# A change to a kernel

A Trainium2 kernel in raw Bass. Each change is traced through the code before it is run; then its result is given, and at the end why.

## The inputs

From the reference program:

~~~python
kernel_name = 'mk_gnn_resnorm_d1_gnn_r64_4a1ac7'
_drawn_inputs = setup_inputs
def setup_inputs(seed: int=0):
    np.random.seed(seed)
    _w = jnp.asarray
    def _rec_inputs():
        import jax
        import jax.numpy as jnp
        _gk = jax.random.key(seed)
        x = -0.0006008 + 1.001 * jax.random.normal(jax.random.fold_in(_gk, 1), (100000, 256), jnp.float32)
        src = jax.random.randint(jax.random.fold_in(_gk, 2), (25000,), 0, 100000, jnp.int32)
        dst = jnp.minimum((100000 * jax.random.uniform(jax.random.fold_in(_gk, 3), (25000,)) ** 2.0).astype(jnp.int32), 99999)
        _o = jnp.argsort(dst, stable=True)
        src = src[_o]
        dst = dst[_o]
        return (x, src, dst)
    x, src, dst = _rec_inputs()
    def _L0_gnn_setup():
        import jax, jax.numpy as jnp
        import numpy as np
        N, E, D = (10000, 5000, 256)
        key = jax.random.key(seed)
        k1, k2, k3, k4 = jax.random.split(key, 4)
        x = jax.random.normal(k1, (N, D), dtype=jnp.float32)
        edge_index = jax.random.randint(k2, (2, E), 0, N, dtype=jnp.int64)
        s = 1.0 / np.sqrt(D)
        w1 = jax.random.uniform(k3, (D, D), dtype=jnp.float32, minval=-s, maxval=s)
        b1 = jnp.zeros((D,), dtype=jnp.float32)
        w2 = jax.random.uniform(k4, (D, D), dtype=jnp.float32, minval=-s, maxval=s)
        b2 = jnp.zeros((D,), dtype=jnp.float32)
        return {'x': x, 'edge_index': edge_index, 'w1': w1, 'b1': b1, 'w2': w2, 'b2': b2}
    _L0_gnn_all = _L0_gnn_setup()
    _L0_gnn_in = {k: v for k, v in _L0_gnn_all.items() if k in ('w1', 'b1', 'w2', 'b2')}
    del _L0_gnn_all
    return {'x': x, 'src': src, 'dst': dst, 'L0_gnn_w1': _L0_gnn_in['w1'], 'L0_gnn_b1': _L0_gnn_in['b1'], 'L0_gnn_w2': _L0_gnn_in['w2'], 'L0_gnn_b2': _L0_gnn_in['b2']}
def setup_inputs(seed=0):
    import zlib
    import numpy as np
    out = dict(_drawn_inputs(seed))
    spreads = {'L0_gnn_b1': (0.0, 0.1), 'L0_gnn_b2': (0.0, 0.1)}
    factors = {}
    for name, (base, spread) in spreads.items():
        noise = np.random.default_rng([zlib.crc32(name.encode()), seed]).standard_normal(out[name].shape)
        drawn = base * np.exp(spread * noise) if base else spread * noise
        out[name] = jnp.asarray(drawn.astype(out[name].dtype))
    for name, factor in factors.items():
        out[name] = (out[name] * factor).astype(out[name].dtype)
    return out
~~~

## The kernel

This version passes the check below. Parts that the changes do not touch are left out, as marked.

~~~python
from contextlib import ExitStack
import concourse.bass as bass
from concourse import mybir
P = 128
ALU = mybir.AluOpType
ACT = mybir.ActivationFunctionType
F32 = mybir.dt.float32
F32R = mybir.dt.float32r
BF16 = mybir.dt.bfloat16
F16 = mybir.dt.float16
I32 = mybir.dt.int32
U = 6
class Step:
    def __init__(self, turn, k):
        self.turn, self.k = turn, k
    def plus(self, n):
        return Step(self.turn, self.k + n)
    def slot(self, slots):
        return self.k % slots
    def within(self, groups):
        return not isinstance(self.turn, int) or 0 <= self.k < groups
    def has(self, n):
        if isinstance(self.turn, int):
            return self.k >= n
        assert U + self.k >= n, "not so in the loop's first turn"
        return True
    def loops(self):
        return not isinstance(self.turn, int)
    def last(self, groups):
        return isinstance(self.turn, int) and self.k == groups - 1
    def times(self, per, more=0):
        return self.turn * (U * per) + (self.k * per + more)
    def visits(self, slots, per):
        return self.turn * (U // slots * per) + (self.k // slots + 1) * per
def steps(engine, body, groups, ahead, behind):
    turns = (groups - ahead) // U
    for n in range(-ahead, U):
        body(Step(0, n))
    with engine.Fori(1, turns) as turn:
        for k in range(U):
            body(Step(turn, k))
    for n in range(turns * U, groups + behind):
        body(Step(0, n))
def gnn_kernel(nc, x, src, dst, w1, b1, w2, b2, out):
    N, D = x.shape
    E, = src.shape
    KD = D // P
    J = 4
    ROWS = J * P
    EG = -(-E // ROWS)
    EP = EG * ROWS
    ET = EG * J
    NG = -(-N // ROWS)
    TAIL = (N - (NG - 1) * ROWS) // J
    NC = NG * J
    QE = 2 * P
    Q = EP // QE
    SHIFT_P, SHIFT_G = 2, 9
    DIGIT = 8
# ... lines 60 to 70 stand in the diff
        def sem(name):
# ... lines 72 to 81 stand in the diff
        b1c = sb("b1c", [P, KD])
        b2row = sb("b2row", [P, D])
        b2parts = sb("b2parts", [P, D], F32R)
        ones = sb("ones", [P, P], F32R)
        onesf = sb("onesf", [P, P])
        below = sb("below", [P, P])
        ident = sb("ident", [P, P])
        b2zero = sb("b2zero", [P, D])
        b2high = sb("b2high", [P, D], F32R)
        onesc = onesf[:, 0:1]
        eps = sb("eps", [P, 1])
# ... lines 93 to 120 stand in the diff
        group_sum = sb("group_sum", [P, NG])
        dst_now = sb("dst_now", [P, NX, J], I32)
        row_now = sb("row_now", [P, 3, J], I32)
        onesg = sb("onesg", [P, NG])
        onese = sb("onese", [P, ET])
        group_scan = sb("group_scan", [P, NG])
        base = sb("base", [P, NG])
        rowf = sb("rowf", [P, NG, J])
        row_idx = sb("row_idx", [P, NC], I32)
        xs = sb("xs", [P, NX, J, D])
# ... lines 131 to 137 left out
        onep, onec = sb("onep", [P, NO, J, P], BF16), sb("onec", [P, NO, J, NC], BF16)
        ys = sb("ys", [P, NY, J, D])
# ... lines 140 to 142 left out
        def over(ring, shape, dt, at=0):
            size = 1
            for n in shape:
                size *= n
            flat = ring[:].rearrange("p " + "abc"[:len(ring.shape) - 1].replace("", " ").strip() + " -> p ("
                                     + "abc"[:len(ring.shape) - 1].replace("", " ").strip() + ")").bitcast(dt)
            names = "abcd"[:len(shape)].replace("", " ").strip()
# ... lines 150 to 157 stand in the diff
        hid_ps = ps("hid_ps", [P, KD, ROWS])
        out_ps = ps("out_ps", [P, J, D])
# ... lines 160 to 198 stand in the diff
        n_agg = [sem(f"n_agg{n}") for n in range(NA)]
        n_xa, n_turned, n_high, n_xt = sem("n_xa"), sem("n_turned"), sem("n_high"), sem("n_xt")
        n_layer1, n_relu, n_hh, n_hl, n_layer2 = (
            sem("n_layer1"), sem("n_relu"), sem("n_hh"), sem("n_hl"), sem("n_layer2"))
        n_y, n_nmean, n_sq, n_std, n_rstd, n_out = (
            sem("n_y"), sem("n_nmean"), sem("n_sq"), sem("n_std"), sem("n_rstd"), sem("n_out"))
        n_stored = [sem(f"n_stored{n}") for n in range(NY)]
# ... lines 206 to 208 left out
        out_groups = out[0:(NG - 1) * ROWS, :].rearrange("(g p j) d -> g p j d", p=P, j=J)
        x_tail = x[N - full:N, :].rearrange("(p j) d -> p j d", j=J)
# ... lines 211 to 216 stand in the diff
        def group(view, step):
            i = step.times(1)
            return view[i] if isinstance(i, int) else view[bass.ds(i, 1)].rearrange("a p j d -> p (a j) d")
# ... lines 220 to 240 stand in the diff
            def edges(i):
                if i.has(0) and i.within(EG):
                    if i.has(NM):
                        sp.wait_ge(e_scan, i.times(KD, KD * (1 - NM)))
# ... lines 245 to 247 left out
                    sp.dma_start(same[:, n, :], row.broadcast_to([P, ROWS])).then_inc(e_same[n], 16)
                m = i.plus(-NM)
                if m.has(0) and m.within(EG):
                    sp.wait_ge(e_agg, m.times(1, 1))
                    sp.dma_start(group(agg_groups, m), ys[:, m.slot(NY), :, :]).then_inc(e_stored[m.slot(NY)], 16)
            steps(sp, edges, EG, 1, NM)
            def nodes(i):
                if i.has(0) and i.within(NG):
                    n = i.slot(NX)
                    if i.has(NX):
                        sp.wait_ge(n_y, i.times(1, 1 - NX))
                    elif i.k == 0:
                        sp.wait_ge(e_turned, EG)
                    if i.last(NG):
                        sp.dma_start(xs[0:TAIL, n, :, :], x_tail).then_inc(n_x[n], 16)
                    else:
                        sp.dma_start(xs[:, n, :, :], group(x_groups, i)).then_inc(n_x[n], 16)
                m = i.plus(-NX)
                if m.has(0) and m.within(NG):
                    sp.wait_ge(n_out, m.times(1, 1))
                    if m.last(NG):
                        sp.dma_start(out_tail, ys[0:TAIL, m.slot(NY), :, :]).then_inc(n_stored[m.slot(NY)], 16)
                    else:
                        sp.dma_start(group(out_groups, m), ys[:, m.slot(NY), :, :]).then_inc(n_stored[m.slot(NY)], 16)
            steps(sp, nodes, NG, 1, NX)
            for n in range(NY):
# ... lines 274 to 282 stand in the diff
            pool.memset(onese[:], 1.0)
            pool.memset(ident[:], 0.0)
            pool.memset(carry_col[:], 0.0)
            pool.memset(carry_scan[:], 0.0)
            pool.memset(b2zero[:], 0.0)
            pool.iota(iota_i[:], pattern=[[1, max(NC, HOT)]], base=0, channel_multiplier=0)
# ... lines 289 to 296 stand in the diff
            pool.affine_select(out=below[:], in_=onesf[:], compare_op=ALU.is_gt, fill=0.0, base=0,
                               pattern=[[1, P]], channel_multiplier=-1)
            pool.tensor_copy(iota_c[:], iota_i[:, 0:NC])
            pool.tensor_copy(iota_p[:], iota_i[:, 0:P])
            pool.tensor_copy(edge_q[:], edge_qi[:]).then_inc(s_iota, 1)
# ... lines 302 to 307 stand in the diff
                    n = i.slot(NX)
# ... lines 309 to 315 stand in the diff
                        pool.indirect_dma_start(
                            xs[:, n, j, :], None, x,
                            bass.IndirectOffsetOnAxis(ap=dst_now[:, n, j:j + 1], axis=0)).then_inc(e_x[n], 16)
            steps(pool, edges, EG, 1, 0)
            pool.wait_ge(t_rows, 1)
            for n in range(NY):
                pool.wait_ge(e_stored[n], 16 * len(range(n, EG, NY)))
            def nodes(i):
                if i.has(0) and i.within(NG):
                    n = i.slot(NA)
                    if i.has(NA):
                        pool.wait_ge(n_xa, i.times(1, 1 - NA))
# ... lines 328 to 330 left out
                    pool.sem_inc(n_issue, 1)
                    for j in range(J):
                        pool.indirect_dma_start(
                            aggs[:, n, j, :], None, agg_rows,
                            bass.IndirectOffsetOnAxis(ap=row_now[:, n, j:j + 1], axis=0),
                            bounds_check=EP - 1, oob_is_err=False).then_inc(n_agg[n], 16)
# ... lines 337 to 342 left out
        def layer1(m, n):
            parts = [(w, v, k) for k in range(KD) for w, v in ((w1h, xth), (w1l, xth), (w1h, xtl))]
# ... lines 345 to 348 left out
        def layer2(n, with_b2):
            parts = [(v, w, k) for k in range(KD) for v, w in ((hh, w2h), (hh, w2l), (hl, w2h))]
            for j in range(J):
                if with_b2:
                    nc.tensor.matmul(out_ps[:, j, :], ones[:], b2parts[:], start=True, stop=False)
                for at, (v, w, k) in enumerate(parts):
                    last = nc.tensor.matmul(out_ps[:, j, :], v[:, n, k, j * P:(j + 1) * P], w[:, k, :],
                                            start=(at == 0 and not with_b2), stop=(at == len(parts) - 1))
            return last
# ... lines 358 to 368 stand in the diff
                        pe.wait_ge(a_hot[d], i.times(1, 1))
                        for j in range(J):
# ... lines 371 to 377 left out
                pe.matmul(hid_ps[:, 1, 0:chunks], onesf[:], digit_total[:, 0:chunks], start=True, stop=True).then_inc(a_prefix[d], 1)
                pe.wait_ge(a_starts[d], 1)
                def place_edges(i):
                    m = i.plus(1)
                    if m.within(EG):
                        pe.wait_ge(b_hot[d], m.times(1, 1))
                        if m.has(1):
                            pe.wait_ge(b_copied[d], m.times(1))
# ... lines 386 to 389 left out
                        last.then_inc(b_turned[d], 1)
                    if i.has(0) and i.within(EG):
                        n = i.slot(2)
                        pe.wait_ge(b_copied[d], i.times(1, 1))
                        if i.has(1):
                            pe.wait_ge(b_masked[d], i.times(1))
                        for j in range(J):
                            for c in range(chunks):
# ... lines 398 to 441 stand in the diff
                    pe.wait_ge(e_x[j.slot(NX)], j.visits(NX, 16 * J))
                    if j.has(1):
                        pe.wait_ge(e_xt, j.times(1))
                    transposes(xs, j.slot(NX)).then_inc(e_turned, 1)
                if i.has(0) and i.within(EG):
                    pe.wait_ge(e_xt, i.times(1, 1))
                    for m in range(KD):
# ... lines 449 to 462 stand in the diff
                    if m.has(1):
# ... lines 464 to 472 stand in the diff
                    pe.wait_ge(n_xa, j.times(1, 1))
                    if j.has(1):
# ... lines 475 to 490 left out
        def _(act):
# ... lines 492 to 554 left out
        def _(dve):
            chain = [0]
            def then(ins):
                chain[0] += 1
# ... lines 559 to 567 stand in the diff
            dve.tensor_copy(w2h[:], w2f[:])
            dve.tensor_copy(b2parts[:], b2zero[:])
            then(dve.tensor_copy(b2high[:], b2row[:]))
            dve.tensor_copy(b2parts[0:1, :], b2row[0:1, :])
# ... lines 572 to 592 stand in the diff
                    return last
                def count_digits(i):
                    if i.has(0) and i.within(EG):
# ... lines 596 to 602 stand in the diff
                    counts = cnt_ps[:, c // 2, c % 2 * ET:(c % 2 + 1) * ET]
                    last = dve.tensor_tensor_scan(digit_scan[:, c, :], onese[:], counts, 0.0, ALU.mult, ALU.add)
                then(last)
                dve.tensor_copy(digit_total[:, 0:chunks], digit_scan[:, 0:chunks, ET - 1]).then_inc(a_total[d], 1)
# ... lines 607 to 612 left out
                for c in range(1, chunks):
                    for before in range(c):
                        then(dve.tensor_tensor(digit_base[:, c:c + 1], digit_base[:, c:c + 1],
                                               hid_ps[:, 1, before:before + 1], ALU.add))
# ... lines 617 to 623 stand in the diff
                def place_edges(i):
                    m = i.plus(1)
                    if m.within(EG):
                        if m.has(2):
                            dve.wait_ge(b_turned[d], m.times(1, -1))
                        one_hot(m, m.slot(2)).then_inc(b_hot[d], 1)
                    if i.has(0) and i.within(EG):
                        dve.wait_ge(b_equal[d], i.times(1, 1))
                        if i.has(2):
                            dve.wait_ge(b_place[d], i.times(1, -1))
# ... lines 634 to 679 stand in the diff
            dve.wait_ge(s_row_turned, 1)
            then(dve.tensor_copy(carry_row[0:1, :], out_ps[0:1, 0, 0:P]))
# ... lines 682 to 686 left out
            dve.scalar_tensor_tensor(run_q[0:Q, :], run_q[0:Q, :], 1.0, edge_q[0:Q, :], ALU.add,
# ... lines 688 to 700 stand in the diff
                    dve.wait_ge(e_layer2, m.times(1, 1))
                    if m.has(NY):
                        dve.wait_ge(e_stored[m.slot(NY)], m.plus(-NY).visits(NY, 16))
# ... lines 704 to 709 left out
                if m.has(0) and m.within(EG):
                    s = m.slot(2)
                    dve.wait_ge(e_same[m.slot(NM)], m.visits(NM, 16))
                    if m.has(2):
                        dve.wait_ge(e_hh, m.times(1, -1))
                    for h in range(KD):
# ... lines 716 to 720 left out
                        dve.tensor_tensor_scan(hsum[:, s, h, :], same[:, m.slot(NM), :], hid[:, s, h, :], before,
# ... lines 722 to 734 stand in the diff
                if m.has(0) and m.within(EG):
                    dve.wait_ge(e_hh, m.times(1, 1))
# ... lines 737 to 765 stand in the diff
                    n = m.slot(NY)
                    dve.wait_ge(n_layer2, m.times(1, 1))
                    if m.has(NY):
                        dve.wait_ge(n_stored[n], m.plus(-NY).visits(NY, 16))
# ... lines 770 to 774 left out
                    dve.tensor_scalar(nmean[:, n, :], ysum[:, n, :], -1.0 / D, None, ALU.mult).then_inc(n_nmean, 1)
                m = i.plus(-1)
                if m.has(0) and m.within(NG):
                    s = m.slot(2)
                    dve.wait_ge(n_hh, m.times(1, 1))
                    dve.tensor_tensor(hl[:, s, :, :], hid[:, s, :, :], hh[:, s, :, :].bitcast(F32),
                                      ALU.subtract).then_inc(n_hl, 1)
# ... lines 782 to 822 left out
~~~

## The check

Each version is built for the chip and then run in the instruction-level simulator with its race detector on. The run must end, and the outputs must be finite and agree with the reference within bounds. A version can fail by a data race, a semaphore race, a deadlock, NaN or inf, wrong values, a read of memory that it has not written, or a refusal by the build. The simulator fills memory that was never written with NaN and refuses most reads of bytes that still belong to an earlier tile.

## Change 1, to the kernel above

~~~diff
--- before.py
+++ after.py
@@ -60,11 +60,9 @@
     LOW = 1 << DIGIT
     CHUNKS = (LOW // P, -(-(N // LOW + 1) // P))
     HOT = max(CHUNKS) * P
-    DLOW = 9
-    VALS = 4
     EPS = 1e-5
     assert D == KD * P and J == 1 << SHIFT_P and ROWS == 1 << SHIFT_G and TAIL * J == N - (NG - 1) * ROWS
-    assert Q <= P and HOT <= 512 and ET * 2 <= 512 and N < 1 << (DLOW + 11) and NG * ROWS > N
+    assert Q <= P and HOT <= 512 and ET * 2 <= 512 and EP < 1 << 16 and N < 1 << 24 and NG * ROWS > N
     with ExitStack() as ctx:
         def sb(name, shape, dt=F32):
             return ctx.enter_context(nc.sbuf_tensor(name, shape, dt))
@@ -72,10 +70,10 @@
             return ctx.enter_context(nc.semaphore(name))
         def ps(name, shape, dt=F32):
             return ctx.enter_context(nc.psum_tensor(name, shape, dt))
-        src_line = nc.dram_tensor("src_line", (EP,), F32, kind="Internal").ap()
+        moved = [nc.dram_tensor(f"moved{d}", (EP, 2), I32, kind="Internal").ap() for d in range(2)]
         same_row = nc.dram_tensor("same_row", (EP,), F32, kind="Internal").ap()
         agg_rows = nc.dram_tensor("agg_rows", (EP, D), F32, kind="Internal").ap()
-        NX, NA, NY, NM, NO = U, 3, 3, 3, 2
+        NX, NA, NY, NM, NO, NP = U, 3, 3, 3, 2, 3
         w1f, w2f = sb("w1f", [P, KD, D]), sb("w2f", [P, KD, D])
         w1h, w1l = sb("w1h", [P, KD, D], F32R), sb("w1l", [P, KD, D], F32R)
         w2h, w2l = sb("w2h", [P, KD, D], F32R), sb("w2l", [P, KD, D], F32R)
@@ -93,28 +91,25 @@
         iota_p = sb("iota_p", [P, P], F16)
         iota_c = sb("iota_c", [P, NC], F16)
         iota_i = sb("iota_i", [P, max(NC, HOT)], I32)
-        src_q, dst_q = sb("src_q", [P, QE], I32), sb("dst_q", [P, QE], I32)
-        src_qf, dst_qf, same_q, prev_q = (sb(n, [P, QE]) for n in ("src_qf", "dst_qf", "same_q", "prev_q"))
+        src_t, dst_t = sb("src_t", [P, ET], I32), sb("dst_t", [P, ET], I32)
+        pair = sb("pair", [P, ET, 2], I32)
+        pair_q, prev_q = sb("pair_q", [P, QE, 2], I32), sb("prev_q", [P, QE, 2], I32)
+        src_qf, dst_qf, same_q = sb("src_qf", [P, QE]), sb("dst_qf", [P, QE]), sb("same_q", [P, QE])
         run_q = sb("run_q", [P, QE])
         edge_q, edge_qi = sb("edge_q", [P, QE]), sb("edge_qi", [P, QE], I32)
         start_q = sb("start_q", [P, QE])
         carry_col, carry_row, carry_scan = sb("carry_col", [P, P]), sb("carry_row", [P, P]), sb("carry_scan", [P, P])
-        src_t = sb("src_t", [P, ET], I32)
-        dst_t = sb("dst_t", [P, ET], I32)
-        srcf_t = sb("srcf_t", [P, ET])
         cnt_t = sb("cnt_t", [P, ET])
         part_i, col_i, col_lo = (sb(n, [P, ET], I32) for n in ("part_i", "col_i", "col_lo"))
         part_t, col_t = sb("part_t", [P, ET]), sb("col_t", [P, ET])
-        vals = [sb(f"vals{n}", [P, VALS, ET]) for n in range(3)]
+        digit_i, digit = sb("digit_i", [P, ET], I32), sb("digit", [P, ET])
         equal = sb("equal", [P, 2, J, P], BF16)
-        place_low, place = sb("place_low", [P, 2, J]), sb("place", [P, 2, J], I32)
-        place_i, place_f = sb("place_i", [P, 2, 2, J], I32), sb("place_f", [P, 2, 2, J])
-        hot_p = sb("hot_p", [P, 2, J, P], F16)
+        place_now, pair_now = sb("place_now", [P, NP, J], I32), sb("pair_now", [P, NP, J, 2], I32)
         digit_total = sb("digit_total", [P, HOT // P])
         digit_base = sb("digit_base", [P, HOT // P])
         starts = sb("starts", [P, HOT // P, ET, 2], BF16)
         belowb, identb = sb("belowb", [P, P], BF16), sb("identb", [P, P], BF16)
-        ones_col, low_one = sb("ones_col", [P, 1], BF16), sb("low_one", [P, 2], BF16)
+        ones_col = sb("ones_col", [P, 1], BF16)
         iota_h = sb("iota_h", [P, HOT], F16)
         count = sb("count", [P, NG, J])
         upto = sb("upto", [P, NG, J])
@@ -150,8 +145,6 @@
             return flat[:, at:at + size].rearrange(f"p ({names}) -> p {names}", **dict(zip("abcd", shape)))
         hot = over(hsum, [2, J, HOT], BF16)
         hot_turned = over(hid, [2, HOT // P, J * P], BF16)
-        hot_t = over(xs, [2, J, VALS, ET], F16)
-        vals_i = over(ys, [VALS, ET], I32)
         digit_scan, digit_before = (over(xa, [HOT // P, ET], F32, n * HOT // P * ET) for n in range(2))
         start_i, start_part = (over(aggs, [HOT // P, ET], I32, n * HOT // P * ET) for n in range(2))
         xt_ps = ps("xt_ps", [P, KD, ROWS])
@@ -160,39 +153,40 @@
         cnt_ps = ps("cnt_ps", [P, 2, ROWS])
         turned_ps = xt_ps[:].rearrange("p k r -> p (k r)").bitcast(BF16).rearrange("p (c r) -> p c r", r=J * P)
         equal_ps = hid_ps[:, 0, :].rearrange("p (j e) -> p j e", j=J)
-        place_ps = hid_ps[:, 1, 0:2 * J * 2].rearrange("p (n j v) -> p n j v", n=2, j=J)
+        place_ps = hid_ps[:, 1, 0:2 * J].rearrange("p (n j) -> p n j", n=2)
         below4 = belowb[:, None, :].broadcast_to([P, J, P])
-        moved_ps = out_ps[:].rearrange("p (a b) d -> p a (b d)", a=2)[:, :, 0:2 * ET]
+        node_ps = out_ps[:].rearrange("p (a b) d -> p a (b d)", a=2)
         def digit_count(c, t):
             at = c % 2 * ET + t
             return cnt_ps[:, c // 2, at:at + 1] if isinstance(t, int) else cnt_ps[:, c // 2, bass.ds(at, 1)]
-        def start_of(c, t):
-            return starts[:, c, t, :] if isinstance(t, int) else starts[:, c, bass.ds(t, 1), :].rearrange("p a v -> p (a v)")
+        def start_of(c, t, v):
+            part = starts[:, c, t, v:v + 1] if isinstance(t, int) else starts[:, c, bass.ds(t, 1), v]
+            return part
         HC = NC // 2
         s_pads = sem("s_pads")
         s_weights, s_lists = sem("s_weights"), sem("s_lists")
         s_const, s_iota, s_split = sem("s_const"), sem("s_iota"), sem("s_split")
-        s_read, s_turned, s_vals = sem("s_read"), sem("s_turned"), sem("s_vals")
         a_hot, a_counted, a_total, a_prefix, a_starts = (
             [sem(f"{n}{d}") for d in range(2)] for n in ("a_hot", "a_counted", "a_total", "a_prefix", "a_starts"))
-        b_hot, b_turned, b_copied, b_equal, b_masked, b_place, b_moved, b_moves = (
+        b_hot, b_turned, b_copied, b_equal, b_masked, b_place, b_now = (
             [sem(f"{n}{d}") for d in range(2)]
-            for n in ("b_hot", "b_turned", "b_copied", "b_equal", "b_masked", "b_place", "b_moved", "b_moves"))
-        s_sorted, s_key_rows, s_key_copied, s_line, s_prev = (
-            sem("s_sorted"), sem("s_key_rows"), sem("s_key_copied"), sem("s_line"), sem("s_prev"))
-        s_sort_ops, b_ops = sem("s_sort_ops"), [sem(f"b_ops{d}") for d in range(2)]
+            for n in ("b_hot", "b_turned", "b_copied", "b_equal", "b_masked", "b_place", "b_now"))
+        b_moved = [[sem(f"b_moved{d}_{n}") for n in range(NP)] for d in range(2)]
+        s_rows, s_read, s_turned = ([sem(f"{n}{d}") for d in range(2)] for n in ("s_rows", "s_read", "s_turned"))
+        s_sorted = sem("s_sorted")
+        s_sort_ops = sem("s_sort_ops")
         s_row_ops, s_row_turned, s_row_copied, s_cols = (
             sem("s_row_ops"), sem("s_row_turned"), sem("s_row_copied"), sem("s_cols"))
         s_same_out = sem("s_same_out")
         e_idx = sem("e_idx")
-        e_issue, n_issue = sem("e_issue"), sem("n_issue")
+        b_issue, e_issue, n_issue = sem("b_issue"), sem("e_issue"), sem("n_issue")
         e_x = [sem(f"e_x{n}") for n in range(NX)]
         e_same = [sem(f"e_same{n}") for n in range(NM)]
         e_turned, e_high, e_xt = sem("e_turned"), sem("e_high"), sem("e_xt")
         e_layer1, e_relu, e_scan, e_hh, e_hl = sem("e_layer1"), sem("e_relu"), sem("e_scan"), sem("e_hh"), sem("e_hl")
         e_layer2, e_agg = sem("e_layer2"), sem("e_agg")
         e_stored = [sem(f"e_stored{n}") for n in range(NY)]
-        e_onehot, e_counted = sem("e_onehot"), sem("e_counted")
+        c_onehot, c_counted = sem("c_onehot"), sem("c_counted")
         t_ops, t_sums, t_rows = sem("t_ops"), sem("t_sums"), sem("t_rows")
         n_x = [sem(f"n_x{n}") for n in range(NX)]
         n_zero = sem("n_zero")
@@ -211,6 +205,9 @@
         out_tail = out[N - full:N, :].rearrange("(p j) d -> p j d", j=J)
         agg_groups = agg_rows.rearrange("(g j p) d -> g p j d", p=P, j=J)
         same_groups = same_row.rearrange("(g r) -> g r", r=ROWS)
+        def pairs(step):
+            i = step.times(J)
+            return pair[:, i:i + J, :] if isinstance(i, int) else pair[:, bass.ds(i, J), :]
         def columns(table, step):
             i = step.times(J)
             return table[:, i:i + J] if isinstance(i, int) else table[:, bass.ds(i, J)]
@@ -220,21 +217,22 @@
         @block.sync
         def _(sp):
             sp.wait_ge(s_pads, 1)
-            whole = E // QE
-            rest = E - whole * QE
-            for tile, lst in ((src_q, src), (dst_q, dst)):
-                sp.dma_start(tile[0:whole, :], lst[0:whole * QE].rearrange("(q r) -> q r", r=QE)).then_inc(s_lists, 16)
-                sp.dma_start(tile[whole:whole + 1, 0:rest], lst[whole * QE:E].rearrange("(q r) -> q r", q=1)).then_inc(s_lists, 16)
+            whole = E // ET
+            rest = E - whole * ET
+            for tile, lst in ((src_t, src), (dst_t, dst)):
+                sp.dma_start(tile[0:whole, :], lst[0:whole * ET].rearrange("(p t) -> p t", t=ET)).then_inc(s_lists, 16)
+                sp.dma_start(tile[whole:whole + 1, 0:rest], lst[whole * ET:E].rearrange("(p t) -> p t", p=1)).then_inc(s_lists, 16)
             for tile, w in ((w1f, w1), (w2f, w2)):
                 sp.dma_start(tile[:], w.rearrange("(k p) n -> p k n", p=P)).then_inc(s_weights, 16)
             for k in range(KD):
                 sp.dma_start(b1c[:, k:k + 1], b1[k * P:(k + 1) * P].rearrange("(p a) -> p a", a=1)).then_inc(s_weights, 16)
             sp.dma_start(b2row[:], b2.rearrange("(a n) -> a n", a=1).broadcast_to([P, D])).then_inc(s_weights, 16)
-            sp.wait_ge(s_key_copied, 1)
-            sp.dma_start(src_line.rearrange("(q r) -> q r", r=QE), src_qf[0:Q, :]).then_inc(s_line, 16)
-            sp.wait_ge(s_line, 16)
-            sp.dma_start(prev_q[0:1, 1:QE], src_line[0:QE - 1].rearrange("(q r) -> q r", q=1)).then_inc(s_prev, 16)
-            sp.dma_start(prev_q[1:Q, :], src_line[QE - 1:EP - 1].rearrange("(q r) -> q r", r=QE)).then_inc(s_prev, 16)
+            for d in range(2):
+                for n in range(NP):
+                    sp.wait_ge(b_moved[d][n], 16 * J * len(range(n, EG, NP)))
+                sp.dma_start(pair_q[0:Q, :, :], moved[d].rearrange("(q r) v -> q r v", r=QE)).then_inc(s_rows[d], 16)
+            sp.dma_start(prev_q[0:1, 1:QE, :], moved[1][0:QE - 1, :].rearrange("(q r) v -> q r v", q=1)).then_inc(s_rows[1], 16)
+            sp.dma_start(prev_q[1:Q, :, :], moved[1][QE - 1:EP - 1, :].rearrange("(q r) v -> q r v", r=QE)).then_inc(s_rows[1], 16)
             sp.wait_ge(s_row_ops, 1)
             sp.dma_start(same_row.rearrange("(q r) -> q r", r=QE), same_q[0:Q, :]).then_inc(s_same_out, 16)
             sp.wait_ge(s_same_out, 16)
@@ -274,9 +272,9 @@
                 sp.wait_ge(n_stored[n], 16 * len(range(n, NG, NY)))
         @block.gpsimd
         def _(pool):
-            pool.memset(src_q[:], N)
-            pool.memset(dst_q[:], 0)
-            pool.memset(prev_q[0:1, 0:1], -1.0).then_inc(s_pads, 1)
+            pool.memset(src_t[:], N)
+            pool.memset(dst_t[:], 0)
+            pool.memset(prev_q[0:1, 0:1, :], -1).then_inc(s_pads, 1)
             pool.memset(onesf[:], 1.0)
             pool.memset(eps[:], EPS)
             pool.memset(onesg[:], 1.0)
@@ -289,8 +287,6 @@
             pool.iota(edge_qi[:], pattern=[[1, QE]], base=0, channel_multiplier=QE).then_inc(s_iota, 1)
             pool.wait_ge(s_iota, 1)
             pool.memset(ones_col[:], 1.0)
-            pool.memset(low_one[:, 0:1], 0.0)
-            pool.memset(low_one[:, 1:2], 1.0)
             pool.tensor_copy(iota_h[:], iota_i[:, 0:HOT])
             pool.affine_select(out=ident[:], in_=ident[:], compare_op=ALU.not_equal, fill=1.0, base=0,
                                pattern=[[-1, P]], channel_multiplier=1)
@@ -302,6 +298,17 @@
             pool.wait_ge(s_iota, 2)
             pool.tensor_copy(belowb[:], below[:])
             pool.tensor_copy(identb[:], ident[:]).then_inc(s_const, 1)
+            for d in range(2):
+                def move(i):
+                    if i.has(0) and i.within(EG):
+                        n = i.slot(NP)
+                        pool.wait_ge(b_now[d], i.times(1, 1))
+                        pool.sem_inc(b_issue, 1)
+                        for j in range(J):
+                            pool.indirect_dma_start(
+                                moved[d], bass.IndirectOffsetOnAxis(ap=place_now[:, n, j:j + 1], axis=0),
+                                pair_now[:, n, j, :], None).then_inc(b_moved[d][n], 16)
+                steps(pool, move, EG, 1, 0)
             pool.wait_ge(s_sorted, 1)
             def edges(i):
                 if i.has(0) and i.within(EG):
@@ -309,7 +316,7 @@
                     if i.has(NX):
                         pool.wait_ge(e_turned, i.times(1, 1 - NX))
                         pool.wait_ge(e_x[n], i.plus(-NX).visits(NX, 16 * J))
-                    pool.tensor_copy(dst_now[:, n, :], columns(dst_t, i)).then_inc(e_idx, 1)
+                    pool.tensor_copy(dst_now[:, n, :], pairs(i)[:, :, 1]).then_inc(e_idx, 1)
                     pool.wait_ge(e_idx, i.times(1, 1))
                     pool.sem_inc(e_issue, 1)
                     for j in range(J):
@@ -358,11 +365,6 @@
         @block.tensor
         def _(pe):
             pe.wait_ge(s_const, 1)
-            pe.wait_ge(s_read, 1)
-            for n, rows in enumerate((src_qf, dst_qf)):
-                for h in range(QE // P):
-                    last = pe.transpose(xt_ps[:, h, n * Q:(n + 1) * Q], rows[0:Q, h * P:(h + 1) * P], ident[0:Q, 0:Q])
-            last.then_inc(s_turned, 1)
             for d, chunks in enumerate(CHUNKS):
                 def count_digits(i):
                     if i.has(0) and i.within(EG):
@@ -398,44 +400,44 @@
                                 tile = hot_turned[:, n, c, j * P:(j + 1) * P]
                                 last = pe.matmul(equal_ps[:, j, :], tile, tile, start=(c == 0), stop=(c == chunks - 1))
                         last.then_inc(b_equal[d], 1)
-                    m = i.plus(-1)
-                    if m.has(0) and m.within(EG):
-                        n = m.slot(2)
-                        pe.wait_ge(b_moves[d], m.times(1, 1))
-                        for j in range(J):
-                            for v in range(0, VALS, 2):
-                                last = pe.matmul(moved_ps[:, v // 2, :], hot_p[:, n, j, :],
-                                                 hot_t[:, n, j, v:v + 2, :].rearrange("p v t -> p (v t)"),
-                                                 start=(not m.loops() and m.k == 0 and j == 0),
-                                                 stop=(m.last(EG) and j == J - 1), skip_group_check=True)
-                        last.then_inc(b_moved[d], 1)
-                    if i.has(0) and i.within(EG):
-                        n = i.slot(2)
+                        if d == 0:
+                            pe.wait_ge(c_onehot, i.times(1, 1))
+                            for j in range(J):
+                                for h in range(2):
+                                    last = pe.matmul(node_ps[:, h, 0:HC], onep[:, i.slot(NO), j, :],
+                                                     onec[:, i.slot(NO), j, h * HC:(h + 1) * HC],
+                                                     start=(not i.loops() and i.k == 0 and j == 0),
+                                                     stop=(i.last(EG) and j == J - 1), skip_group_check=True)
+                            last.then_inc(c_counted, 1)
                         pe.wait_ge(b_masked[d], i.times(1, 1))
                         if i.has(2):
-                            pe.wait_ge(b_moves[d], i.times(1, -1))
+                            pe.wait_ge(b_now[d], i.times(1, -1))
                         for j in range(J):
                             for c in range(chunks):
-                                pe.matmul(place_ps[:, n, j, :], hot_turned[:, n, c, j * P:(j + 1) * P],
-                                          start_of(c, i.times(J, j)), start=(c == 0), stop=False)
-                            last = pe.matmul(place_ps[:, n, j, :], equal[:, n, j, :], low_one[:], start=False, stop=True)
+                                for v in range(2):
+                                    pe.matmul(place_ps[:, n, j:j + 1], hot_turned[:, n, c, j * P:(j + 1) * P],
+                                              start_of(c, i.times(J, j), v), start=(c == 0 and v == 0), stop=False)
+                            last = pe.matmul(place_ps[:, n, j:j + 1], equal[:, n, j, :], ones_col[:], start=False, stop=True)
                         last.then_inc(b_place[d], 1)
-                steps(pe, place_edges, EG, 1, 1)
-            pe.wait_ge(s_sorted, 1)
-            keys = srcf_t[:].rearrange("p (q h) -> p h q", h=QE // P)
-            for h in range(QE // P):
-                last = pe.transpose(xt_ps[0:Q, h, 0:P], keys[:, h, :], ident[:])
-            last.then_inc(s_key_rows, 1)
+                steps(pe, place_edges, EG, 1, 0)
+                pe.wait_ge(s_read[d], 1)
+                for n, rows in enumerate((src_qf, dst_qf)):
+                    for h in range(QE // P):
+                        last = pe.transpose(xt_ps[:, h, n * Q:(n + 1) * Q], rows[0:Q, h * P:(h + 1) * P], ident[0:Q, 0:Q])
+                last.then_inc(s_turned[d], 1)
+            pe.wait_ge(t_sums, 1)
+            pe.matmul(cnt_ps[:, 0, 0:NG], below[:], group_sum[:], start=True, stop=True)
+            pe.matmul(cnt_ps[:, 1, 0:NG], onesf[:], group_sum[:], start=True, stop=True).then_inc(t_sums, 1)
             pe.wait_ge(s_row_copied, 1)
             pe.transpose(out_ps[:, 0, 0:P], carry_col[:], ident[:]).then_inc(s_row_turned, 1)
             pe.wait_ge(s_row_copied, 2)
             pe.transpose(out_ps[:, 2, 0:P], carry_scan[:], ident[:]).then_inc(s_row_turned, 1)
             pe.wait_ge(s_row_copied, 3)
             for h in range(QE // P):
-                last = pe.transpose(xt_ps[:, h, 0:Q], run_q[0:Q, h * P:(h + 1) * P], ident[0:Q, 0:Q])
+                last = pe.transpose(cnt_ps[:, h, 0:Q], run_q[0:Q, h * P:(h + 1) * P], ident[0:Q, 0:Q])
             last.then_inc(s_row_turned, 1)
             pe.wait_ge(s_split, 1)
-            pe.wait_ge(s_cols, 1)
+            pe.wait_ge(s_sorted, 1)
             def edges(i):
                 j = i.plus(1)
                 if j.within(EG):
@@ -449,14 +451,6 @@
                         if i.has(1):
                             pe.wait_ge(e_relu, i.times(KD, m + 1 - KD))
                         layer1(m, i.slot(2)).then_inc(e_layer1, 1)
-                    pe.wait_ge(e_onehot, i.times(1, 1))
-                    for j in range(J):
-                        for h in range(2):
-                            last = pe.matmul(cnt_ps[:, h, 0:HC], onep[:, i.slot(NO), j, :],
-                                             onec[:, i.slot(NO), j, h * HC:(h + 1) * HC],
-                                             start=(not i.loops() and i.k == 0 and j == 0),
-                                             stop=(i.last(EG) and j == J - 1), skip_group_check=True)
-                    last.then_inc(e_counted, 1)
                 m = i.plus(-2)
                 if m.has(0) and m.within(EG):
                     pe.wait_ge(e_hl, m.times(1, 1))
@@ -464,9 +458,6 @@
                         pe.wait_ge(e_agg, m.times(1))
                     layer2(m.slot(2), False).then_inc(e_layer2, 1)
             steps(pe, edges, EG, 1, 2)
-            pe.wait_ge(t_sums, 1)
-            pe.matmul(xt_ps[:, 0, 0:NG], below[:], group_sum[:], start=True, stop=True)
-            pe.matmul(xt_ps[:, 1, 0:NG], onesf[:], group_sum[:], start=True, stop=True).then_inc(t_sums, 1)
             def nodes(i):
                 j = i.plus(1)
                 if j.within(NG):
@@ -559,9 +550,6 @@
                 ins.then_inc(s_sort_ops, 1)
                 dve.wait_ge(s_sort_ops, chain[0])
             dve.wait_ge(s_const, 1)
-            dve.wait_ge(s_lists, 64)
-            dve.tensor_copy(src_qf[0:Q, :], src_q[0:Q, :])
-            dve.tensor_copy(dst_qf[0:Q, :], dst_q[0:Q, :]).then_inc(s_read, 1)
             dve.wait_ge(s_weights, 16 * (3 + KD))
             dve.tensor_copy(ones[:], onesf[:])
             dve.tensor_copy(w1h[:], w1f[:])
@@ -572,21 +560,37 @@
             dve.tensor_tensor(b2parts[32:33, :], b2row[32:33, :], b2high[32:33, :].bitcast(F32), ALU.subtract)
             dve.tensor_tensor(w1l[:], w1f[:], w1h[:].bitcast(F32), ALU.subtract)
             dve.tensor_tensor(w2l[:], w2f[:], w2h[:].bitcast(F32), ALU.subtract).then_inc(s_split, 1)
-            dve.wait_ge(s_turned, 1)
-            for n, tiles in enumerate((src_t, dst_t)):
-                for h in range(QE // P):
-                    last = dve.tensor_copy(tiles[:].rearrange("p (q h) -> p q h", h=QE // P)[:, :, h],
-                                           xt_ps[:, h, n * Q:(n + 1) * Q])
-            then(last)
-            dve.tensor_single_scalar(vals_i[:, 0, :], src_t[:], DIGIT, ALU.logical_shift_right)
-            dve.tensor_single_scalar(vals_i[:, 1, :], src_t[:], LOW - 1, ALU.bitwise_and)
-            dve.tensor_single_scalar(vals_i[:, 2, :], dst_t[:], DLOW, ALU.logical_shift_right)
-            then(dve.tensor_single_scalar(vals_i[:, 3, :], dst_t[:], (1 << DLOW) - 1, ALU.bitwise_and))
-            dve.tensor_copy(vals[0][:], vals_i[:]).then_inc(s_vals, 1)
+            dve.wait_ge(s_lists, 64)
+            dve.tensor_scalar(part_i[:], src_t[:], SHIFT_P, P - 1, ALU.logical_shift_right, ALU.bitwise_and)
+            dve.tensor_scalar(col_i[:], src_t[:], SHIFT_G, SHIFT_P, ALU.logical_shift_right, ALU.logical_shift_left)
+            dve.tensor_scalar(col_lo[:], src_t[:], J - 1, None, ALU.bitwise_and)
+            dve.tensor_copy(pair[:, :, 0], src_t[:])
+            then(dve.tensor_copy(pair[:, :, 1], dst_t[:]))
+            dve.tensor_copy(part_t[:], part_i[:])
+            then(dve.tensor_tensor(col_t[:], col_i[:], col_lo[:], ALU.add))
+            def node_table():
+                then(dve.tensor_copy(upto[:, :, 0], count[:, :, 0]))
+                for j in range(1, J):
+                    then(dve.tensor_tensor(upto[:, :, j], upto[:, :, j - 1], count[:, :, j], ALU.add))
+                dve.tensor_copy(group_sum[:], upto[:, :, J - 1]).then_inc(t_sums, 1)
+                then(dve.tensor_scalar(count[:], count[:], 0.0, float(1 << 20), ALU.is_equal, ALU.mult))
+                then(dve.scalar_tensor_tensor(rowf[:], upto[:], -1.0, count[:], ALU.add, ALU.add))
+                dve.wait_ge(t_sums, 2)
+                then(dve.tensor_tensor_scan(group_scan[:], onesg[:], cnt_ps[:, 1, 0:NG], 0.0, ALU.mult, ALU.add))
+                then(dve.tensor_tensor(base[:], group_scan[:], cnt_ps[:, 1, 0:NG], ALU.subtract))
+                then(dve.tensor_tensor(base[:], base[:], cnt_ps[:, 0, 0:NG], ALU.add))
+                for j in range(J):
+                    last = dve.tensor_tensor(rowf[:, :, j], rowf[:, :, j], base[:], ALU.add)
+                then(last)
+                dve.tensor_copy(row_idx[:].rearrange("p (g j) -> p g j", j=J), rowf[:]).then_inc(t_rows, 1)
             for d, chunks in enumerate(CHUNKS):
-                mine, digit = vals[d], 1 - d
+                if d == 0:
+                    then(dve.tensor_single_scalar(digit_i[:], pair[:, :, 0], LOW - 1, ALU.bitwise_and))
+                else:
+                    then(dve.tensor_single_scalar(digit_i[:], pair[:, :, 0], DIGIT, ALU.logical_shift_right))
+                then(dve.tensor_copy(digit[:], digit_i[:]))
                 def one_hot(i, n):
-                    digits = columns(mine[:, digit, :], i)
+                    digits = columns(digit, i)
                     for j in range(J):
                         last = dve.tensor_scalar(hot[:, n, j, 0:chunks * P], iota_h[:, 0:chunks * P], digits[:, j:j + 1],
                                                  None, ALU.is_equal)
@@ -596,7 +600,6 @@
                         if i.has(2):
                             dve.wait_ge(a_counted[d], i.times(1, -1))
                         one_hot(i, i.slot(2)).then_inc(a_hot[d], 1)
-                dve.wait_ge(s_vals, d + 1)
                 steps(dve, count_digits, EG, 1, 0)
                 dve.wait_ge(a_counted[d], EG)
                 for c in range(chunks):
@@ -617,7 +620,7 @@
                 for c in range(chunks):
                     last = dve.tensor_scalar(start_i[:, c, :], digit_before[:, c, :], digit_base[:, c:c + 1], None, ALU.add)
                 then(last)
-                then(dve.tensor_single_scalar(start_part[:, 0:chunks, :], start_i[:, 0:chunks, :], 8, ALU.logical_shift_right))
+                then(dve.tensor_single_scalar(start_part[:, 0:chunks, :], start_i[:, 0:chunks, :], 0xFF00, ALU.bitwise_and))
                 then(dve.tensor_copy(starts[:, 0:chunks, :, 0], start_part[:, 0:chunks, :]))
                 then(dve.tensor_single_scalar(start_part[:, 0:chunks, :], start_i[:, 0:chunks, :], 255, ALU.bitwise_and))
                 dve.tensor_copy(starts[:, 0:chunks, :, 1], start_part[:, 0:chunks, :]).then_inc(a_starts[d], 1)
@@ -634,46 +637,48 @@
                         dve.tensor_tensor(equal[:, i.slot(2), :, :], equal_ps, below4, ALU.mult).then_inc(b_masked[d], 1)
                     m = i.plus(-1)
                     if m.has(0) and m.within(EG):
-                        n = m.slot(2)
+                        n = m.slot(NP)
                         dve.wait_ge(b_place[d], m.times(1, 1))
-                        dve.tensor_copy(place_low[:, n, :], place_ps[:, n, :, 1]).then_inc(b_ops[d], 1)
-                        dve.wait_ge(b_ops[d], m.times(4, 1))
-                        dve.scalar_tensor_tensor(place[:, n, :], place_ps[:, n, :, 0], 256.0, place_low[:, n, :],
-                                                 ALU.mult, ALU.add).then_inc(b_ops[d], 1)
-                        dve.wait_ge(b_ops[d], m.times(4, 2))
-                        dve.tensor_single_scalar(place_i[:, n, 0, :], place[:, n, :], P - 1, ALU.bitwise_and)
-                        dve.tensor_single_scalar(place_i[:, n, 1, :], place[:, n, :], 7, ALU.logical_shift_right).then_inc(b_ops[d], 1)
-                        dve.wait_ge(b_ops[d], m.times(4, 3))
-                        dve.tensor_copy(place_f[:, n, :, :], place_i[:, n, :, :]).then_inc(b_ops[d], 1)
-                        dve.wait_ge(b_ops[d], m.times(4, 4))
-                        if m.has(2):
-                            dve.wait_ge(b_moved[d], m.times(1, -1))
-                        moving = [columns(mine[:, v, :], m) for v in range(VALS)]
+                        if m.has(NP):
+                            dve.wait_ge(b_moved[d][n], m.plus(-NP).visits(NP, 16 * J))
+                        dve.tensor_copy(pair_now[:, n, :, :], pairs(m))
+                        dve.tensor_copy(place_now[:, n, :], place_ps[:, m.slot(2), :]).then_inc(b_now[d], 1)
+                    if d == 0 and i.has(0) and i.within(EG):
+                        n = i.slot(NO)
+                        if i.has(NO):
+                            dve.wait_ge(c_counted, i.times(1, 1 - NO))
+                        parts, cols = columns(part_t, i), columns(col_t, i)
                         for j in range(J):
-                            dve.tensor_scalar(hot_p[:, n, j, :], iota_p[:], place_f[:, n, 0, j:j + 1], None, ALU.is_equal)
-                            for v in range(VALS):
-                                last = dve.tensor_scalar(hot_t[:, n, j, v, :], iota_c[:, 0:ET], place_f[:, n, 1, j:j + 1],
-                                                         moving[v][:, j:j + 1], ALU.is_equal, ALU.mult)
-                        last.then_inc(b_moves[d], 1)
+                            dve.tensor_scalar(onep[:, n, j, :], iota_p[:], parts[:, j:j + 1], None, ALU.is_equal)
+                            last = dve.tensor_scalar(onec[:, n, j, :], iota_c[:], cols[:, j:j + 1], None, ALU.is_equal)
+                        last.then_inc(c_onehot, 1)
                 steps(dve, place_edges, EG, 1, 1)
-                dve.wait_ge(b_moved[d], EG)
-                dve.tensor_copy(vals[d + 1][:].rearrange("p (a v) t -> p a (v t)", a=2), moved_ps).then_inc(s_vals, 1)
-            dve.wait_ge(s_vals, 3)
-            done = vals[2]
-            dve.scalar_tensor_tensor(srcf_t[:], done[:, 0, :], float(LOW), done[:, 1, :], ALU.mult, ALU.add)
-            dve.scalar_tensor_tensor(src_t[:], done[:, 0, :], float(LOW), done[:, 1, :], ALU.mult, ALU.add)
-            dve.scalar_tensor_tensor(dst_t[:], done[:, 2, :], float(1 << DLOW), done[:, 3, :],
-                                     ALU.mult, ALU.add).then_inc(s_sorted, 1)
-            dve.wait_ge(s_key_rows, 1)
-            dve.tensor_copy(src_qf[0:Q, :].rearrange("q (h r) -> q h r", r=P), xt_ps[0:Q, :, 0:P]).then_inc(s_key_copied, 1)
-            dve.wait_ge(s_key_copied, 1)
+                if d == 0:
+                    dve.wait_ge(c_counted, EG)
+                    flat = count[:].rearrange("p g j -> p (g j)")
+                    for h in range(2):
+                        last = dve.tensor_copy(flat[:, h * HC:(h + 1) * HC], node_ps[:, h, 0:HC])
+                    then(last)
+                else:
+                    node_table()
+                dve.wait_ge(s_rows[d], 16 if d == 0 else 48)
+                dve.tensor_copy(src_qf[0:Q, :], pair_q[0:Q, :, 0])
+                dve.tensor_copy(dst_qf[0:Q, :], pair_q[0:Q, :, 1]).then_inc(s_read[d], 1)
+                dve.wait_ge(s_turned[d], 1)
+                tiles = pair[:].rearrange("p (q h) v -> p q h v", h=QE // P)
+                for n in range(2):
+                    for h in range(QE // P):
+                        last = dve.tensor_copy(tiles[:, :, h, n], xt_ps[:, h, n * Q:(n + 1) * Q])
+                if d == 0:
+                    then(last)
+                else:
+                    last.then_inc(s_sorted, 1)
             chain[0] = 0
             def then(ins):
                 chain[0] += 1
                 ins.then_inc(s_row_ops, 1)
                 dve.wait_ge(s_row_ops, chain[0])
-            dve.wait_ge(s_prev, 32)
-            then(dve.tensor_tensor(same_q[0:Q, :], prev_q[0:Q, :], src_qf[0:Q, :], ALU.is_equal))
+            then(dve.tensor_tensor(same_q[0:Q, :], prev_q[0:Q, :, 0], pair_q[0:Q, :, 0], ALU.is_equal))
             then(dve.scalar_tensor_tensor(start_q[0:Q, :], same_q[0:Q, :], 0.0, edge_q[0:Q, :], ALU.is_equal, ALU.mult))
             then(dve.tensor_tensor_scan(run_q[0:Q, :], start_q[0:Q, :], start_q[0:Q, :], 0.0, ALU.max, ALU.max))
             dve.tensor_copy(carry_col[0:Q, 0:1], run_q[0:Q, QE - 1:QE]).then_inc(s_row_copied, 1)
@@ -688,13 +693,8 @@
                                      ALU.add).then_inc(s_row_copied, 1)
             dve.wait_ge(s_row_turned, 3)
             for h in range(QE // P):
-                last = dve.tensor_copy(cnt_t[:].rearrange("p (q h) -> p q h", h=QE // P)[:, :, h], xt_ps[:, h, 0:Q])
-            last.then_inc(s_cols, 1)
-            dve.tensor_scalar(part_i[:], src_t[:], SHIFT_P, P - 1, ALU.logical_shift_right, ALU.bitwise_and)
-            dve.tensor_scalar(col_i[:], src_t[:], SHIFT_G, SHIFT_P, ALU.logical_shift_right, ALU.logical_shift_left)
-            then(dve.tensor_scalar(col_lo[:], src_t[:], J - 1, None, ALU.bitwise_and))
-            dve.tensor_copy(part_t[:], part_i[:])
-            then(dve.tensor_tensor(col_t[:], col_i[:], col_lo[:], ALU.add))
+                last = dve.tensor_copy(cnt_t[:].rearrange("p (q h) -> p q h", h=QE // P)[:, :, h], cnt_ps[:, h, 0:Q])
+            then(last)
             def edges(i):
                 m = i.plus(-3)
                 if m.has(0) and m.within(EG):
@@ -722,13 +722,6 @@
                                                ALU.mult, ALU.add).then_inc(e_scan, 1)
                 j = i.plus(1)
                 if j.within(EG):
-                    if j.has(NO):
-                        dve.wait_ge(e_counted, j.times(1, 1 - NO))
-                    parts, cols = columns(part_t, j), columns(col_t, j)
-                    for t in range(J):
-                        dve.tensor_scalar(onep[:, j.slot(NO), t, :], iota_p[:], parts[:, t:t + 1], None, ALU.is_equal)
-                        last = dve.tensor_scalar(onec[:, j.slot(NO), t, :], iota_c[:], cols[:, t:t + 1], None, ALU.is_equal)
-                    last.then_inc(e_onehot, 1)
                     dve.wait_ge(e_high, j.times(1, 1))
                     dve.tensor_tensor(xtl[:, j.slot(2), :, :], xt_ps[:], xth[:, j.slot(2), :, :].bitcast(F32),
                                       ALU.subtract).then_inc(e_xt, 1)
@@ -737,29 +730,6 @@
                     dve.tensor_tensor(hl[:, s, :, :], hsum[:, s, :, :], hh[:, s, :, :].bitcast(F32),
                                       ALU.subtract).then_inc(e_hl, 1)
             steps(dve, edges, EG, 1, 3)
-            chain[0] = 0
-            def then(ins):
-                chain[0] += 1
-                ins.then_inc(t_ops, 1)
-                dve.wait_ge(t_ops, chain[0])
-            dve.wait_ge(e_counted, EG)
-            flat = count[:].rearrange("p g j -> p (g j)")
-            dve.tensor_copy(flat[:, 0:HC], cnt_ps[:, 0, 0:HC])
-            then(dve.tensor_copy(flat[:, HC:NC], cnt_ps[:, 1, 0:HC]))
-            then(dve.tensor_copy(upto[:, :, 0], count[:, :, 0]))
-            for j in range(1, J):
-                then(dve.tensor_tensor(upto[:, :, j], upto[:, :, j - 1], count[:, :, j], ALU.add))
-            dve.tensor_copy(group_sum[:], upto[:, :, J - 1]).then_inc(t_sums, 1)
-            then(dve.tensor_scalar(count[:], count[:], 0.0, float(1 << 20), ALU.is_equal, ALU.mult))
-            then(dve.scalar_tensor_tensor(rowf[:], upto[:], -1.0, count[:], ALU.add, ALU.add))
-            dve.wait_ge(t_sums, 2)
-            then(dve.tensor_tensor_scan(group_scan[:], onesg[:], xt_ps[:, 1, 0:NG], 0.0, ALU.mult, ALU.add))
-            then(dve.tensor_tensor(base[:], group_scan[:], xt_ps[:, 1, 0:NG], ALU.subtract))
-            then(dve.tensor_tensor(base[:], base[:], xt_ps[:, 0, 0:NG], ALU.add))
-            for j in range(J):
-                last = dve.tensor_tensor(rowf[:, :, j], rowf[:, :, j], base[:], ALU.add)
-            then(last)
-            dve.tensor_copy(row_idx[:].rearrange("p (g j) -> p g j", j=J), rowf[:]).then_inc(t_rows, 1)
             def nodes(i):
                 m = i.plus(-2)
                 if m.has(0) and m.within(NG):
~~~

### Trace

1. The diff in order.
- Constants: DLOW and VALS go; the assert gains `EP < 1 << 16`.
- DRAM and SBUF: `src_line` becomes `moved[0..1]` (25088, 2). `pair`, `pair_q`, `digit_i`, `digit`, `place_now`, `pair_now` arrive; `vals`, `hot_p`, `place*` and `hot_t` go.
- PSUM views: `place_ps` is `hid_ps[:, 1, 0:8]`; `node_ps` lies over `out_ps`.
- Semaphores: `b_now`, `b_moved[d][n]`, and per-pass `s_rows`, `s_read`, `s_turned`; `c_onehot`/`c_counted`; `b_issue`.
- SP: lists load as (p t); each pass reloads `pair_q`.
- Pool: pads, scatter of pairs, `dst_now` from `pairs(i)`.
- PE: node counting moves to pass 0; per-pass transposes; the `t_sums` matmuls move from after the edge groups to after the sort; the run transposes go to `cnt_ps`.
- DVE: `node_table()` is called inside pass 1; new place/pair copies; the tail after the edges is removed.

2. Sizes. EG=49, EP=25088, ET=196, NG=196, NC=784, Q=98, CHUNKS=(2, 4), HOT=512. 25088 < 65536 holds. ET*2=392 fits 512. HC=392 float columns fit a 2 KiB bank.

3. List load. whole = 25000//196 = 127, rest = 25000 − 24892 = 108. Partition 127 gets 108 entries, and the other 88 stay at the pads `src_t = N`, `dst_t = 0`. SP waits for `s_pads`. Does the new order (edge = p*196+t) break the sort? The first pass may start from any order. The second must keep the first's order: `pair_q` row q, column h*128+p goes to tile column 2q+h, so place = 128*t+p, the order in which the second pass counts. Within a node the result is a sum, so edge order changes only rounding. This closes.

4. Starts. `start_i & 0xFF00` gives k*256 with k at most 98, exact in BF16; the low part is at most 255, also exact. Their sum with the masked count gathers in fp32. Values are right. `start_of` is a [128, 1] moving operand in both forms, and output `j:j+1` matches it.

5. Pass-0 node counting. DVE trip i: hot(i+1), wait `b_equal` i+1, mask, wait `b_place` i, copies, then `c_onehot` i+1. PE trip i: `b_equal`, then wait `c_onehot` i+1, count, wait `b_masked` i+1. Of the places, DVE needs only that of trip i−1 before raising `c_onehot` for trip i, and PE gave that a trip earlier. For i=2, DVE waits `c_counted` ≥ 1, met by PE's trip 0. No cycle. `start` on the first group clears each bank of `out_ps` once, and later groups accumulate.

6. Scatter. Trip m uses slot m%3; DVE reuses it after `b_moved[d][n]` reaches m.plus(-3).visits(3, 64). For m=3 that is 64: four DMAs of 16. SP's final wait for slot 0 is 64*17, as range(0,49,3) has 17 members. Places are unique, so no destination repeats within a DMA. `s_rows[1]` collects 16 (`pair_q`) + 32 (`prev_q`) = 48, as DVE waits. `s_rows[0]` gets 16.

7. Bank of `place_ps`. The old PE code waited `b_moves` for m=i−1 before writing place(i), so DVE had finished reading place(i−1). The removed block took that wait with it. Now PE waits `b_masked` i+1 and `b_now` at i.times(1,-1) = i−1, which covers trips 0..i−2. DVE reads place(i−1) after raising `b_masked` for i. So for i=2 PE writes slot 0 while DVE may read slot 1: different columns, one bank and the same quadrants. The Trainium skill's PSUM page says that any two engines in one bank × quadrant at once collide, whatever the address. This is a possible fault that depends on timing; the bytes themselves are disjoint.

8. Pass ends. For d=0 PE finishes `steps(...)` and executes `pe.wait_ge(s_read[d], 1)`. DVE waits `c_counted` 49, copies the counts, waits `s_rows[0]` 16, and raises `s_read[0]`. PE transposes into `xt_ps`, whose last turned data was already copied (`b_copied` 49 waited). DVE copies to `pair` and goes on. Pass 0 ends cleanly as far as waits go.

9. Pass 1 end: does the moved node table keep its partner? DVE, in the `else` branch at d=1, calls `node_table()` before `dve.wait_ge(s_rows[d], ...)`. Inside:
`dve.tensor_copy(group_sum[:], ...).then_inc(t_sums, 1)` makes `t_sums` 1, and later `dve.wait_ge(t_sums, 2)` wants 2.
The second increment is PE's `pe.matmul(cnt_ps[:, 1, 0:NG], onesf[:], group_sum[:], ...).then_inc(t_sums, 1)`, placed after the `for d` loop.
Before it, still inside the loop at d=1, PE runs `pe.wait_ge(s_read[d], 1)`.
`s_read[1]` rises only by DVE's `dve.tensor_copy(dst_qf[0:Q, :], pair_q[0:Q, :, 1]).then_inc(s_read[d], 1)`, which stands after `node_table()` on DVE.

10. Can anything else break that cycle? In the printed lines `t_sums` is raised only by those two instructions, and `s_read[1]` only by that one copy. The left-out Activation lines are unchanged; an extra increment of `t_sums` there would have upset the same 1-then-2 protocol of the passing version. `s_read` is now a list, and its former producer was DVE alone. DVE's waits block its own later instructions, and PE's wait blocks its later matmuls. So with `t_sums`=1 and `s_read[1]`=0, DVE waits for PE and PE for DVE, whatever the timing.

11. Consequences. `s_turned[1]`, `s_sorted` and `t_rows` never rise; Pool stops at `s_sorted` and SP at `s_row_ops`. The edge and node phases never begin.

12. Weighing. The cycle of step 9 is certain on every schedule. The bank overlap of step 7 comes earlier in the run, but it needs simultaneous access and touches disjoint columns; it is the rival outcome if the detector counts whole banks. The forecast is a deadlock between VectorE and TensorE at the end of the second sort pass.

Verdict before the run: it deadlocks (chance of passing: 2 in 100).

### Result

The version failed with a data race.

~~~text
PsumBankConflict: PSUM bank conflict (core 0): PE WRITE(hid_ps) and the earlier DVE READ(hid_ps) both use PSUM bank 3, partitions 0-31, and nothing orders them: the earlier instruction is DVE instruction #1208 and engine PE is only synchronized with DVE instructions through #1206.
Prior Instruction I-9699 : DVE TensorCopy out=[dt.int32@place_now_set:[[12, 128], [1, 4]]] in=[dt.float32@hid_ps_set+512:[[1024, 128], [1, 4]]]  update:S[b_now1]++1
Current Instruction I-4115 :  PE Matmult wait:S[b_masked1]>=2 out=[dt.float32@hid_ps_set+516:[[1024, 128], [1, 1]]] in=[dt.bfloat16@starts_set+8:[[1568, 128], [1, 1]], dt.bfloat16@hid_set+2048:[[4096, 128], [1, 128]]] start_tensor_calc=True stop_tensor_calc=False tile_size=(128, 128) tile_position=(0, 0) 
~~~

## Trying a fix

Step 7 found this: DVE #1208 reads slot 0 of `place_ps` at hid_ps+512 while I-4115, released by `b_masked1` 2, writes +516 in bank 3. PE must wait for every earlier place copy. Step 9's `t_sums` cycle needs its own cure: the partner matmuls before `s_read[1]`.

~~~diff
--- before.py
+++ after.py
@@ -411,6 +411,6 @@
                             last.then_inc(c_counted, 1)
                         pe.wait_ge(b_masked[d], i.times(1, 1))
-                        if i.has(2):
-                            pe.wait_ge(b_now[d], i.times(1, -1))
+                        if i.has(1):
+                            pe.wait_ge(b_now[d], i.times(1))
                         for j in range(J):
                             for c in range(chunks):
@@ -421,4 +421,8 @@
                         last.then_inc(b_place[d], 1)
                 steps(pe, place_edges, EG, 1, 0)
+                if d == 1:
+                    pe.wait_ge(t_sums, 1)
+                    pe.matmul(cnt_ps[:, 0, 0:NG], below[:], group_sum[:], start=True, stop=True)
+                    pe.matmul(cnt_ps[:, 1, 0:NG], onesf[:], group_sum[:], start=True, stop=True).then_inc(t_sums, 1)
                 pe.wait_ge(s_read[d], 1)
                 for n, rows in enumerate((src_qf, dst_qf)):
@@ -426,7 +430,4 @@
                         last = pe.transpose(xt_ps[:, h, n * Q:(n + 1) * Q], rows[0:Q, h * P:(h + 1) * P], ident[0:Q, 0:Q])
                 last.then_inc(s_turned[d], 1)
-            pe.wait_ge(t_sums, 1)
-            pe.matmul(cnt_ps[:, 0, 0:NG], below[:], group_sum[:], start=True, stop=True)
-            pe.matmul(cnt_ps[:, 1, 0:NG], onesf[:], group_sum[:], start=True, stop=True).then_inc(t_sums, 1)
             pe.wait_ge(s_row_copied, 1)
             pe.transpose(out_ps[:, 0, 0:P], carry_col[:], ident[:]).then_inc(s_row_turned, 1)
~~~

Before place(i), PE now waits for `b_now` to reach i, so the copy of place(i-1) has ended. DVE raises that count from place(i-1) alone, so no cycle arises. The node sums now run before `s_read[1]`, when DVE has long finished reading the digit counts in `cnt_ps`. What remains is a hidden fault in the scatter, the reload or the left-out Activation lines, none of which has run to its end in this version. Chance of passing: 80 in 100.

The patched version passed the check.

The run confirms that the patched version passes, but it was not run on a chip. The patch cures the race and gives up the overlap of PE's place(i) with DVE's copy of place(i-1) in pass 1; a bank for each slot would keep it. The `t_sums` hunk was not tested alone. "from place(i-1) alone" is false: DVE also waits `b_equal` and `b_moved`. "none of which has run to its end" is false of pass 0's scatter.

## Why change 1 failed

The deciding rule is the message's, and the PSUM page agrees: two engines in one bank × quadrant at once collide even on disjoint columns, raise an error and can return wrong data. Before the change, PE's `b_moves` wait for trip i−1 gave the order; in pass 0 `c_onehot` replaces it. A chip would be harmed whenever the accesses overlap in time; no run shows how often.

The trace in hindsight. Step 7 reached the reported kind of pair, the place copy and the next place write, but called it "a possible fault that depends on timing". Step 12 then ranked it below the deadlock because "it needs simultaneous access", leaving open whether the detector counts whole banks. That was the wrong step: a race detector needs only missing order, and it is missing long before the end of the pass.

Step 7 also failed to separate the passes. The `c_onehot` wait quoted in step 5 closes the gap in pass 0, so only pass 1 is exposed, first at i=1 rather than the chosen i=2.

The deadlock of steps 9 and 10 follows from the printed lines, but no run showed it, since the race stopped the failing version first. The patched version does not have it, because its `if d == 1:` block issues the `t_sums` matmuls before `pe.wait_ge(s_read[d], 1)`.

To carry over. When a change removes a stage between a PSUM reader and the next write, check by bank and quadrant, separately for each pass, which remaining wait covers the previous trip's read. An unordered pair early in the run is met before a certain deadlock later.
